# A change to a kernel

A Trainium2 kernel in raw Bass. Each change is traced through the code before it is run; then its result is given, and at the end why.

## The inputs

From the reference program:

~~~python
kernel_name = 'mk_xattn_seq_d4_seqx_r8_913f70'
~~~

The reference program's inputs, by name, type and shape:

~~~text
x: float32 [4, 512, 128]
ctx_2048: float32 [4, 77, 256]
mask_S_fk1: float32 [512]
mask_S_fk0: float32 [512]
L0_xattn_Wq: float32 [128, 1024]
L0_xattn_Wk: float32 [256, 1024]
L0_xattn_Wv: float32 [256, 1024]
L0_xattn_Wo: float32 [1024, 128]
L0_xattn_bo: float32 [128]
L0_xattn_token_indices_A: int32 [2]
L0_xattn_token_indices_B: int32 [2]
L1_xattn_wq: float32 [128, 128]
L1_xattn_wk: float32 [256, 32]
L1_xattn_wv: float32 [256, 32]
L1_xattn_wo: float32 [128, 128]
L1_xattn_norm_w: float32 [128]
L2_xattn_Wq: float32 [128, 1024]
L2_xattn_Wk: float32 [256, 1024]
L2_xattn_Wv: float32 [256, 1024]
L2_xattn_Wo: float32 [1024, 128]
L2_xattn_bo: float32 [128]
L2_xattn_token_indices_A: int32 [2]
L2_xattn_token_indices_B: int32 [2]
L3_xattn_Wq: float32 [128, 1024]
L3_xattn_Wk: float32 [256, 1024]
L3_xattn_Wv: float32 [256, 1024]
L3_xattn_Wo: float32 [1024, 128]
L3_xattn_bo: float32 [128]
L3_xattn_token_indices_A: int32 [2]
L3_xattn_token_indices_B: int32 [2]
~~~

## The kernel

This version passes the check below. Parts that the changes do not touch are left out, as marked.

~~~python
from contextlib import ExitStack
import concourse.bass as bass
from concourse import mybir
F32 = mybir.dt.float32
F32R = mybir.dt.float32r
I32 = mybir.dt.int32
ALU = mybir.AluOpType
ACT = mybir.ActivationFunctionType
AX = mybir.AxisListType
LAYERS = 4
BATCH, SEQ, C = 4, 512, 128
KEYS, CTX = 77, 256
HEADS, HDIM = 16, 64
INNER = HEADS * HDIM
P = 128
TILES = BATCH * SEQ // P
TPB = SEQ // P
HK = HEADS * KEYS
BK = BATCH * KEYS
CHUNKS = [(c * P, min(P, HK - c * P)) for c in range((HK + P - 1) // P)]
NCHUNK = len(CHUNKS)
LAST_ROWS = CHUNKS[-1][1]
KC = CTX // P
PAIRS = INNER // P
SUPPRESS = 20.0
NORMED, NORM_EPS = 1, 1e-5
NORMED_HDIM, NORMED_GROUPS = C // HEADS, 4
RING = 4
MARKED = 4
PIECE = 512
WRING = 6
SCORE_COLS = [(0, 512), (512, 512), (1024, HK - 1024)]
FIRST_SLOT_BANK, OUT_BANK = 3, 7
def pieces(l):
    many = [0] if l == NORMED else [0, 1, 2, 3]
    return ([("wk", i) for i in many] + [("wq", i) for i in range(2)] + [("wv", i) for i in many]
            + [("wo", i) for i in range(2)])
PIECES = [(l, name, i) for l in range(LAYERS) for name, i in pieces(l)]
PIECE_AT = {piece: n for n, piece in enumerate(PIECES)}
SPLIT = [piece for piece in PIECES if piece[1] != "wo"]
SPLIT_BY_VECTOR = [(0, "wk", 1), (0, "wk", 3), (0, "wq", 1)]
def cols_of(l, name):
    return 2 * P if l == NORMED and name in ("wk", "wv") else PIECE
def k_pair(l, c):
    return 0 if l == NORMED else c // 2
def k_unit(l, c):
    return 0 if l == NORMED else c
def paired(l):
    return l == LAYERS - 1
def outs(l):
    return [(t, 2) for t in range(0, TILES, 2)] if paired(l) else [(t, 4) for t in range(0, TILES, 4)]
def out_parts(l):
    n = 2 if paired(l) else 4
    return [(NCHUNK * i // n, NCHUNK * (i + 1) // n) for i in range(n)]
def tile_step(l, s, first=(), late=()):
    steps = list(first)
    if 0 <= s + 3 < TILES:
        steps += [("scores", l, s + 3)]
    if 0 <= s < TILES:
        steps += [("turn", l, s)]
    steps += list(late)
    if 0 <= s + 3 < TILES:
        steps += [("shift", l, s + 3), ("exp", l, s + 3)]
    if 0 <= s + 2 < TILES:
        steps += [("sum", l, s + 2)]
    return steps
def out_step(l, n):
    each = len(out_parts(l))
    return [("out", l, n)] + ([("residual", l, n // each)] if n % each == each - 1 else [])
def split(l, *names):
    return [("split", l, (name, i)) for name, i in names if (name, i) in pieces(l)]
def k_steps(l, p):
    return [("k", l, p)] if p <= k_pair(l, PAIRS - 1) else []
def v_steps(l, p):
    return [("v", l, p)] if p <= k_pair(l, PAIRS - 1) else []
def next_k(l, s):
    if l == LAYERS:
        return []
    return {1: split(l, ("wk", 0), ("wk", 1)), 3: split(l, ("wk", 2)), 5: split(l, ("wk", 3)) + [("ctx", l, 0)],
            6: k_steps(l, 0), 7: split(l, ("wq", 0)), 8: k_steps(l, 1), 9: split(l, ("wq", 1)), 10: k_steps(l, 2),
            11: split(l, ("wv", 0)), 12: k_steps(l, 3)}.get(s, [])
def m_steps(l, *cs):
    return [("m", l, c) for c in cs]
def w_steps(l, *cs):
    return [("w", l, c) for c in cs]
def head_of(l):
    before = [out_step(l - 1, n) for n in range(12, 16)] if l >= 1 else [[]] * 4
    steps = tile_step(l, -3, v_steps(l, 0) + split(l, ("wv", 2))) + before[0]
    steps += tile_step(l, -2, v_steps(l, 1) + split(l, ("wv", 3))) + before[1]
    steps += tile_step(l, -1, v_steps(l, 2) + v_steps(l, 3)) + before[2]
    steps += tile_step(l, 0, w_steps(l, 0, 1, 2, 3)) + before[3]
    return steps
def body_of(l):
    steps = []
    vw = {1: w_steps(l, 4, 5, 6, 7) + [("vw", l, BATCH), ("vw", l, 0)], 2: [("vw", l, 1)], 3: [("vw", l, 2)],
          4: [("vw", l, 3)]}
    for s in range(1, 13):
        steps += tile_step(l, s, vw.get(s, []) + next_k(l + 1, s))
        if s >= 4:
            steps += out_step(l, s - 4)
    return steps
def tail_of(l):
    steps = tile_step(l, 13, m_steps(l + 1, 0, 1, 2, 3) + split(l + 1, ("wv", 1))) + out_step(l, 9)
    steps += tile_step(l, 14, m_steps(l + 1, 4, 5)) + out_step(l, 10)
    steps += tile_step(l, 15, m_steps(l + 1, 6, 7)) + out_step(l, 11)
    return steps
def last_out(n):
    each = len(out_parts(LAYERS - 1))
    return out_step(LAYERS - 1, n) + ([("final", LAYERS - 1, n // each)] if n % each == each - 1 else [])
def last_body():
    l, steps, n = LAYERS - 1, [], 0
    vw = {1: w_steps(l, 4, 5, 6, 7) + [("vw", l, BATCH), ("vw", l, 0)], 2: [("vw", l, 1)], 3: [("vw", l, 2)],
          4: [("vw", l, 3)]}
    for s in range(1, 16):
        steps += tile_step(l, s, vw.get(s, []))
        while n < 16 and n <= s - 4 + max(0, s - 12) and 2 * (n // 2) + 1 < s:
            steps += last_out(n)
            n += 1
    for n in range(n, 16):
        steps += last_out(n)
    return steps
FIRST = (split(0, ("wk", 0)) + [("ctx", 0, 0)] + split(0, ("wk", 1)) + k_steps(0, 0) + split(0, ("wk", 2))
         + k_steps(0, 1) + split(0, ("wk", 3), ("wq", 0)) + k_steps(0, 2) + [("marks", 0, 0)] + split(0, ("wq", 1))
         + m_steps(0, 0, 1) + k_steps(0, 3) + [("x", 0, 0)] + m_steps(0, 2, 3) + [("x", 0, 1)] + m_steps(0, 4, 5)
         + split(0, ("wv", 0)) + [("x", 0, 2)] + m_steps(0, 6, 7) + split(0, ("wv", 1)) + [("x", 0, 3)])
SCHEDULE = FIRST + head_of(0)
for at_layer in range(LAYERS - 1):
    SCHEDULE = SCHEDULE + body_of(at_layer) + tail_of(at_layer) + head_of(at_layer + 1)
SCHEDULE = SCHEDULE + last_body()
if NORMED >= 1:
    with_sums = []
    for done in SCHEDULE:
        with_sums += [done, ("sums", NORMED, done[2])] if done[:2] == ("residual", NORMED - 1) else [done]
    SCHEDULE = with_sums
COUNT = {}
for done in SCHEDULE:
    COUNT[done[0]] = COUNT.get(done[0], 0) + 1
    COUNT[done] = COUNT[done[0]]
def nth(name, l, n):
    return COUNT[name, l, n]
SLOTS = {"ctx": 1, "k": 1, "m": 1, "v": 1, "w": 1, "vw": 1, "turn": 2, "sums": 1, "final": 1}
BANKS = {"ctx": (2,), "k": (2,), "m": (2,), "v": (2,), "w": (2,), "vw": (2,), "turn": (2, 1), "sums": (1,), "final": (1,)}
FREED_BY_DVE = ("ctx", "k", "m")
SLOT, FULL, BY_ACT, BY_DVE, FREED = {}, {}, {}, {}, []
full = by_act = by_dve = 0
for step in SCHEDULE:
    for i in range(SLOTS.get(step[0], 0)):
        key = (*step, i)
        SLOT[key] = len(FREED)
        full += 1 if step[0] in ("k", "v") and step[1] == NORMED else BANKS[step[0]][i]
        FULL[key] = full
        if not (step[0] == "final" and step[2] % 2):
            by_act += 1
            BY_ACT[key] = by_act
        if step[0] in FREED_BY_DVE or step[0] == "final" and step[2] % 2:
            by_dve += 1
            BY_DVE[key] = by_dve
        FREED.append(("dve", by_dve) if key in BY_DVE else ("act", by_act))
def build(nc, x, ctx, w, vectors, idx, ranks, out):
    with ExitStack() as stack:
        def sb(name, shape, dt=F32):
            return stack.enter_context(nc.sbuf_tensor(name, shape, dt))
        def lent(name, shape, dt=F32):
            with nc.sbuf_tensor(name, shape, dt) as tensor:
                return tensor
        def sem(name):
            return stack.enter_context(nc.semaphore(name))
        ps = stack.enter_context(nc.psum_tensor("ps", [P, 8, 512], F32))
        scores_ps = ps[:, 0:3].rearrange("p a n -> p (a n)")[:, 0:HK]
        vectors_sb = sb("vectors_sb", [P, P + LAYERS + 2 + 2 * TPB])
        ident_sb = vectors_sb[:, 0:P]
        bo_sb = vectors_sb[:, P:P + LAYERS]
        norm_w = vectors_sb[:, P + LAYERS:P + LAYERS + 1]
        mask_sb = vectors_sb[:, P + LAYERS + 2:].rearrange("p (s j) -> p s j", j=TPB)
        xsq = sb("xsq", [P, SEQ])
        xT = sb("xT", [P, BATCH, SEQ])
        xT_hi = sb("xT_hi", [P, BATCH, SEQ], F32R)
# ... lines 178 to 183 left out
        ctx_sb = sb("ctx_sb", [KEYS, BATCH, CTX])
        ctx_hi = sb("ctx_hi", [P, KC, BK], F32R)
        ctx_lo = sb("ctx_lo", [P, KC, BK], F32R)
        w_sb = lent("w_sb", [P, WRING, PIECE])
        w_lo = sb("w_lo", [P, WRING, PIECE], F32R)
        w_hi = sb("w_hi", [P, WRING, PIECE], F32R)
        m_hi = sb("m_hi", [P, BATCH, HEADS, KEYS], F32R)
        m_lo = sb("m_lo", [P, BATCH, HEADS, KEYS], F32R)
        vwT = lent("vwT", [P, BATCH, HEADS, KEYS])
        kT_hi = sb("kT_hi", [P, PAIRS, BK], F32R)
        kT_lo = sb("kT_lo", [P, PAIRS, BK], F32R)
        vw = sb("vw", [P, BATCH, NCHUNK, C])
# ... lines 196 to 198 left out
        tot = sb("tot", [P, RING, HEADS])
        rec = sb("rec", [P, RING, HEADS])
        pT = sb("pT", [P, 2, NCHUNK, SEQ])
        out_sb = sb("out_sb", [P, TILES // 2, 2 * C])
        used = [0]
        def scratch(*shape):
            size = 1
            for n in shape:
                size *= n
            at = used[0]
            used[0] += size
            flat = pT[0:KEYS, 1].rearrange("p c n -> p (c n)")[:, at:at + size]
            if len(shape) == 1:
                return flat
            names = "abc"[:len(shape)]
            return flat.rearrange(f"p ({' '.join(names)}) -> p {' '.join(names)}", **dict(zip(names, shape)))
        side_bias = sb("side_bias", [P, 2, TPB])
        in_place = sb("in_place", [P, LAYERS, 2, MARKED])
# ... lines 217 to 219 left out
        key_sb = ranks_sb[:, 0:2]
        keys_sb = ranks_sb[:, 2:2 + KEYS]
        before_sb = ranks_sb[:, 2 + KEYS:2 + 2 * KEYS]
        upto_sb = ranks_sb[:, 2 + 2 * KEYS:]
# ... lines 224 to 229 left out
        marked = scratch(LAYERS)
        plain = scratch(LAYERS)
        rank = scratch(3, LAYERS)
        sides = scratch(LAYERS, 2, MARKED)
        key_ones = scratch(P)
        order = sb("order", [KEYS, LAYERS, KEYS])
        s_idx, s_const, s_ctx, s_x = sem("s_idx"), sem("s_const"), sem("s_ctx"), sem("s_x")
        s_load = [sem(f"s_load{i}") for i in range(WRING)]
        s_stored = sem("s_stored")
        s_zero, s_half, s_setup = sem("s_zero"), sem("s_half"), sem("s_setup")
        s_marked, s_cum_mm, s_order = sem("s_marked"), sem("s_cum_mm"), sem("s_order")
        s_sides, s_ind_mm, s_ind = sem("s_sides"), sem("s_ind_mm"), sem("s_ind")
        s_bias = sem("s_bias")
        s_whi, s_wlo, s_wlo_dve = sem("s_whi"), sem("s_wlo"), sem("s_wlo_dve")
        s_full, s_act, s_dve = sem("s_full"), sem("s_act"), sem("s_dve")
        s_xhi, s_xlo = sem("s_xhi"), sem("s_xlo")
# ... lines 246 to 251 left out
        def by_head(ap):
            return ap.rearrange("p (h k) -> p h k", k=KEYS)
        def slot_banks(step, l, n, i=0):
            return FIRST_SLOT_BANK + 2 * (SLOT[step, l, n, i] % 2)
        def piece_slot(l, name, i):
            return PIECE_AT[l, name, i] % WRING
        def halves(w_part, l, name, i):
            at = w_part[:, piece_slot(l, name, i), 0:cols_of(l, name)]
            return at.rearrange("p (k n) -> p k n", k=KC)
        def by_pair(w_part, l, name, c):
            return w_part[:, piece_slot(l, name, c // 4), c % 4 * C:(c % 4 + 1) * C]
        def run(does):
            for name, l, n in SCHEDULE:
                if name in does:
                    does[name](l, n)
        def x_cols(l, g):
            t, n = outs(l)[g]
            return t // TPB, slice(t % TPB * P, (t % TPB + n) * P)
        def residuals(l, t):
            g = [i for i, (first, n) in enumerate(outs(l)) if first <= t < first + n][0]
            return nth("residual", l, g)
        @block.sync
# ... lines 274 to 298 left out
        def _(pe):
            def keep_warm(n):
                for _ in range(n):
                    nc.tensor.matmul(ps[:, OUT_BANK], xsq[:, 0:P], xsq[:], start=True, stop=True)
            def take(step, l, n, i=0):
                at = SLOT[step, l, n, i]
                if at >= 2:
                    by, count = FREED[at - 2]
                    pe.wait_ge(s_dve if by == "dve" else s_act, count)
                return slot_banks(step, l, n, i)
            def wait_split(l, name, i):
                piece = (l, name, i)
                if piece in SPLIT_BY_VECTOR:
                    pe.wait_ge(s_wlo_dve, SPLIT_BY_VECTOR.index(piece) + 1)
                else:
                    pe.wait_ge(s_wlo, len([p for p in SPLIT[:SPLIT.index(piece) + 1] if p not in SPLIT_BY_VECTOR]))
            pe.wait_ge(s_zero, 1)
            keep_warm(2)
            pe.wait_ge(s_idx, 32)
            pe.wait_ge(s_marked, 1)
            nc.tensor.matmul(ps[0:KEYS, 0, 0:LAYERS], before_sb, marked, start=True, stop=True)
            nc.tensor.matmul(ps[0:KEYS, 0, LAYERS:2 * LAYERS], upto_sb, marked, start=True, stop=True).then_inc(s_cum_mm, 1)
            keep_warm(2)
            def marks(l, _):
                pe.wait_ge(s_sides, 1)
                pe.wait_ge(s_half, 1)
                nc.tensor.matmul(ps[:, 1, 0:LAYERS * 2 * MARKED], key_ones, sides.rearrange("p l s j -> p (l s j)"),
                                 start=True, stop=True).then_inc(s_ind_mm, 1)
            def turn_ctx(l, _):
                bank = take("ctx", l, 0)
                if l == 0:
                    pe.wait_ge(s_order, 1)
                    pe.wait_ge(s_ctx, 16)
                for kc in range(KC):
                    for b in range(BATCH):
                        mm = nc.tensor.matmul(ps[:, bank + kc, b * KEYS:(b + 1) * KEYS], ctx_sb[:, b, kc * P:(kc + 1) * P],
                                              order[:, l], start=True, stop=True)
                    mm.then_inc(s_full, 1)
            def context_product(bank, l, name, p, u):
                hi, lo = halves(w_hi, l, name, p), halves(w_lo, l, name, p)
                at = slice(u * P, (u + 1) * P)
                passes = [(part[:, kc, at], context[:, kc])
                          for kc in range(KC) for part, context in ((hi, ctx_hi), (hi, ctx_lo), (lo, ctx_hi))]
                for n, (part, context) in enumerate(passes):
                    mm = nc.tensor.matmul(ps[:, bank + u, 0:BK], part, context, start=(n == 0), stop=(n == len(passes) - 1))
                mm.then_inc(s_full, 1)
# ... lines 345 to 356 left out
            def m(l, c):
                bank = take("m", l, c)
                pe.wait_ge(s_dve, BY_DVE["k", l, k_pair(l, c), 0])
                if c % 4 == 0:
                    wait_split(l, "wq", c // 4)
                q_hi, q_lo, n = by_pair(w_hi, l, "wq", c), by_pair(w_lo, l, "wq", c), k_unit(l, c)
                for step, (q, kT) in enumerate(((q_hi, kT_hi), (q_hi, kT_lo), (q_lo, kT_hi))):
                    for i in range(2):
                        rows = slice(HDIM * i, HDIM * i + HDIM)
                        mm = nc.tensor.matmul(ps[:, bank + i, 0:BK], q[rows], kT[rows, n], start=(step == 0), stop=(step == 2))
                        if step == 2:
                            mm.then_inc(s_full, 1)
            def w_(l, c):
                bank = take("w", l, c)
                if c % 4 == 0:
                    at = PIECE_AT[l, "wo", c // 4]
                    pe.wait_ge(s_load[at % WRING], 16 * (at // WRING + 1))
                pe.wait_ge(s_act, BY_ACT["v", l, k_pair(l, c), 0])
                for i in range(2):
                    rows = slice(HDIM * i, HDIM * i + HDIM)
                    nc.tensor.matmul(ps[:, bank + i, 0:BK], by_pair(w_sb, l, "wo", c)[rows], vT[rows, k_unit(l, c)],
                                     start=True, stop=True).then_inc(s_full, 1)
            def turn_vw(l, b):
                bank = take("vw", l, b)
                pe.wait_ge(s_act, BY_ACT["w", l, PAIRS - 1, 0])
                if b < BATCH:
                    flat = vwT[:, b].rearrange("p h k -> p (h k)")
                    for c in range(8):
                        mm = nc.tensor.transpose(ps[:, bank + c // 4, c % 4 * P:(c % 4 + 1) * P],
                                                 flat[:, c * P:(c + 1) * P], ident_sb)
                        if c % 4 == 3:
                            mm.then_inc(s_full, 1)
                else:
                    for i in range(2 * BATCH):
                        at, rows = CHUNKS[8 + i % 2]
                        flat = vwT[:, i // 2].rearrange("p h k -> p (h k)")
                        mm = nc.tensor.transpose(ps[0:rows, bank + i // 4, i % 4 * P:(i % 4 + 1) * P],
                                                 flat[:, at:at + rows], ident_sb)
                        if i % 4 == 3:
                            mm.then_inc(s_full, 1)
            def scores(l, t):
                b, j = t // TPB, t % TPB
                if t == 0:
                    pe.wait_ge(s_dve, BY_DVE["m", l, PAIRS - 1, 0])
                if j == 0:
                    pe.wait_ge(s_xlo, l * BATCH + b + 1)
                if l * TILES + t >= 1:
                    pe.wait_ge(s_shift, l * TILES + t)
                hi, lo = xT_hi[:, b, j * P:(j + 1) * P], xT_lo[:, b, j * P:(j + 1) * P]
                flat_hi, flat_lo = (m_[:, b].rearrange("p h k -> p (h k)") for m_ in (m_hi, m_lo))
                for bank, (at, n) in enumerate(SCORE_COLS):
                    for step, (x_, m_) in enumerate(((hi, flat_hi), (hi, flat_lo), (lo, flat_hi))):
                        mm = nc.tensor.matmul(ps[:, bank, 0:n], x_, m_[:, at:at + n], start=(step == 0), stop=(step == 2))
                mm.then_inc(s_scores, 1)
            def turn(l, t):
                pe.wait_ge(s_prob, l * TILES + t + 1)
# ... lines 413 to 423 left out
            def output(l, n):
# ... lines 425 to 428 left out
                if part == 0:
                    pe.wait_ge(s_act, max(BY_ACT["turn", l, t + tiles - 1, 1], BY_ACT["vw", l, b, 0]))
                    if nth("residual", l, g) >= 2:
                        pe.wait_ge(s_resid, nth("residual", l, g) - 1)
                for c in range(*parts[part]):
                    rows = CHUNKS[c][1]
                    mm = nc.tensor.matmul(ps[:, OUT_BANK, 0:tiles * P], vw[0:rows, b, c],
                                          pT[0:rows, b % 2, c, j * P:(j + tiles) * P],
# ... lines 437 to 456 left out
        def _(act):
            act.dma_start(ranks_sb, ranks).then_inc(s_idx, 16)
            act.dma_start(ctx_sb[:], ctx).then_inc(s_ctx, 16)
            def split_w(l, piece):
                name, i = piece
                at, cols = PIECE_AT[l, name, i], cols_of(l, name)
                act.wait_ge(s_load[at % WRING], 16 * (at // WRING + 1))
                nc.scalar.copy(w_hi[:, at % WRING, 0:cols], w_sb[:, at % WRING, 0:cols]).then_inc(s_whi, 1)
            def turn_ctx(l, _):
                bank = slot_banks("ctx", l, 0)
                act.wait_ge(s_full, FULL["ctx", l, 0, 0])
                nc.scalar.copy(ctx_hi[:], ps[:, bank:bank + 2, 0:BK]).then_inc(s_act, 1)
            def k(l, p):
# ... lines 470 to 478 left out
            def two_heads(tensor, c):
                return tensor[:, :, 2 * c:2 * c + 2].rearrange("p b h k -> p h b k")
            def m(l, c):
                bank = slot_banks("m", l, c)
                act.wait_ge(s_full, FULL["m", l, c, 0])
                both = ps[:, bank:bank + 2, 0:BK].rearrange("p h (b k) -> p h b k", k=KEYS)
                if l == NORMED:
                    if c == 0:
                        act.wait_ge(s_const, 16)
                    nc.scalar.activation(two_heads(m_hi, c), both, ACT.Copy, scale=norm_w).then_inc(s_act, 1)
                else:
                    nc.scalar.copy(two_heads(m_hi, c), both).then_inc(s_act, 1)
            def w_(l, c):
                bank = slot_banks("w", l, c)
                act.wait_ge(s_full, FULL["w", l, c, 0])
                nc.scalar.copy(two_heads(vwT, c), ps[:, bank:bank + 2, 0:BK].rearrange("p h (b k) -> p h b k", k=KEYS)
                               ).then_inc(s_act, 1)
# ... lines 496 to 526 left out
            def first_x(_, b):
                act.wait_ge(s_x, 16 * BATCH)
                nc.scalar.copy(xT_hi[:, b], xT[:, b]).then_inc(s_xhi, 1)
# ... lines 530 to 551 left out
        def _(dve):
            done = [0]
            def chain(ins):
                done[0] += 1
                ins.then_inc(s_setup, 1)
                dve.wait_ge(s_setup, done[0])
# ... lines 558 to 568 left out
            nc.vector.tensor_tensor(marked, in_a, in_b, ALU.add).then_inc(s_marked, 1)
            dve.wait_ge(s_marked, 1)
            chain(nc.vector.tensor_scalar(plain, marked, -1.0, 1.0, ALU.mult, ALU.add))
            dve.wait_ge(s_cum_mm, 1)
            nc.vector.tensor_tensor(rank[:, 0], ps[0:KEYS, 0, 0:LAYERS], marked, ALU.mult)
            chain(nc.vector.scalar_tensor_tensor(rank[:, 1], ps[0:KEYS, 0, LAYERS:2 * LAYERS], key_sb[:, 0:1], plain,
                                                 ALU.add, ALU.mult))
            chain(nc.vector.tensor_tensor(rank[:, 2], rank[:, 0], rank[:, 1], ALU.add))
            for l in range(LAYERS):
# ... lines 578 to 585 left out
            chain(nc.vector.tensor_scalar(side_bias[:], mask_sb, 1.0, SUPPRESS * HDIM ** 0.5, ALU.subtract, ALU.mult))
            def marks(_, n):
                dve.wait_ge(s_ind_mm, 1)
                nc.vector.tensor_copy(in_place[:].rearrange("p l s j -> p (l s j)"), ps[:, 1, 0:LAYERS * 2 * MARKED]
                                      ).then_inc(s_ind, 1)
                dve.wait_ge(s_ind, 1)
                wide = [P, LAYERS, TPB, MARKED]
                for side, to in ((0, bias_a), (1, bias)):
                    last = nc.vector.tensor_tensor(to[:], side_bias[:, side].unsqueeze(1).unsqueeze(3).to_broadcast(wide),
                                                   in_place[:, :, side].unsqueeze(2).to_broadcast(wide), ALU.mult)
                last.then_inc(s_bias, 1)
                dve.wait_ge(s_bias, 1)
                nc.vector.tensor_tensor(bias[:], bias[:], bias_a[:], ALU.add).then_inc(s_bias, 1)
# ... lines 599 to 605 left out
            def turn_ctx(l, _):
                bank = slot_banks("ctx", l, 0)
                dve.wait_ge(s_act, BY_ACT["ctx", l, 0, 0])
                nc.vector.tensor_tensor(ctx_lo[:], ps[:, bank:bank + 2, 0:BK], ctx_hi[:].bitcast(F32), ALU.subtract
                                        ).then_inc(s_dve, 1)
# ... lines 611 to 616 left out
            def m(l, c):
                bank = slot_banks("m", l, c)
                dve.wait_ge(s_act, BY_ACT["m", l, c, 0])
                if l == NORMED:
                    for i in range(2):
                        last = nc.vector.scalar_tensor_tensor(
                            m_lo[:, :, 2 * c + i], ps[:, bank + i, 0:BK].rearrange("p (b k) -> p b k", k=KEYS), norm_w,
                            m_hi[:, :, 2 * c + i].bitcast(F32), ALU.mult, ALU.subtract)
                    last.then_inc(s_dve, 1)
                else:
                    hi, lo = (m_[:, :, 2 * c:2 * c + 2].rearrange("p b h k -> p h b k") for m_ in (m_hi, m_lo))
                    nc.vector.tensor_tensor(lo, ps[:, bank:bank + 2, 0:BK].rearrange("p h (b k) -> p h b k", k=KEYS),
                                            hi.bitcast(F32), ALU.subtract).then_inc(s_dve, 1)
            def shift(l, t):
                n = l * TILES + t
                dve.wait_ge(s_scores, n + 1)
                by_heads = by_head(scores_ps)
                if l != NORMED:
                    if l == 0 and t == 0:
                        dve.wait_ge(s_bias, 2)
                    places = by_heads[:, :, 0:MARKED]
                    nc.vector.tensor_tensor(places, places, bias[:, l, t % TPB].unsqueeze(1).to_broadcast(
                        [P, HEADS, MARKED]), ALU.add).then_inc(s_biased, 1)
                    dve.wait_ge(s_biased, nth("shift", l, t) - (TILES if l > NORMED else 0))
                nc.vector.tensor_reduce(mx[:, t % RING], by_heads, AX.X, ALU.max).then_inc(s_max, 1)
                if t >= RING:
                    dve.wait_ge(s_full, FULL["turn", l, t - RING, 1])
                elif l >= 1:
                    dve.wait_ge(s_full, FULL["turn", l - 1, TILES - RING + t, 1])
                dve.wait_ge(s_max, n + 1)
                nc.vector.tensor_tensor(by_head(prob[:, t % RING]), by_heads,
                                        mx[:, t % RING].unsqueeze(2).to_broadcast([P, HEADS, KEYS]), ALU.subtract
                                        ).then_inc(s_shift, 1)
# ... lines 650 to 674 left out
        def _(pool):
# ... lines 676 to 679 left out
            def split_w(l, piece):
                if (l, *piece) in SPLIT_BY_VECTOR:
                    return
                at, cols = PIECE_AT[(l, *piece)] % WRING, cols_of(l, piece[0])
                pool.wait_ge(s_whi, nth("split", l, piece))
                nc.gpsimd.tensor_tensor(w_lo[:, at, 0:cols], w_sb[:, at, 0:cols], w_hi[:, at, 0:cols].bitcast(F32),
                                        ALU.subtract).then_inc(s_wlo, 1)
            def first_x(_, b):
                pool.wait_ge(s_xhi, b + 1)
                nc.gpsimd.tensor_tensor(xT_lo[:, b], xT[:, b], xT_hi[:, b].bitcast(F32), ALU.subtract).then_inc(s_xlo, 1)
            def split_x(l, g):
                if l == LAYERS - 1:
                    return
# ... lines 693 to 698 left out
            def normalise(l, t):
                pool.wait_ge(s_rec, l * TILES + t + 1)
                nc.gpsimd.tensor_tensor(by_head(prob[:, t % RING]), by_head(prob[:, t % RING]),
                                        rec[:, t % RING].unsqueeze(2).to_broadcast([P, HEADS, KEYS]),
                                        ALU.mult).then_inc(s_prob, 1)
            run({"split": split_w, "x": first_x, "residual": split_x, "sums": sums, "sum": normalise})
def lay_out(inputs):
    import numpy as np
    big = ("L0_xattn_", None, "L2_xattn_", "L3_xattn_")
# ... lines 708 to 710 left out
    def row(half, c, i):
        return HDIM * half + NORMED_HDIM * (c // NORMED_GROUPS) + i
# ... lines 713 to 744 left out
    bo = np.stack([a[name + "bo"] if name else np.zeros((C,), np.float32) for name in big], axis=1)
    none = np.full((2,), -1000, np.int32)
    rows = [np.concatenate([a[name + "token_indices_A"], a[name + "token_indices_B"]] if name else [none, none])
            for name in big]
    d["idx"] = np.broadcast_to(np.stack(rows).astype(np.int32), (KEYS, LAYERS, 4))
    masks = np.stack([a["mask_S_fk1"], a["mask_S_fk0"]]).reshape(2, TPB, P).transpose(2, 0, 1)
    d["vectors"] = np.concatenate([np.eye(P, dtype=np.float32), bo, a["L1_xattn_norm_w"][:, None],
                                   np.zeros((P, 1), np.float32), masks.reshape(P, -1)], axis=1)
    at = np.arange(KEYS, dtype=np.float32)
    d["ranks"] = np.concatenate([np.stack([at, at - KEYS], axis=1), np.broadcast_to(at, (KEYS, KEYS)),
                                 (at[:, None] < at[None, :]), (at[:, None] >= at[None, :])], axis=1).astype(np.float32)
    return d
def kernel(**inputs):
# ... lines 758 to 762 left out
    for name, value in lay_out(inputs).items():
        value = np.ascontiguousarray(value)
        arrays[f"in_{name}"] = value
        aps[name] = nc.dram_tensor(f"in_{name}", value.shape, mybir.dt.from_np(value.dtype), kind="ExternalInput").ap()
    out = nc.dram_tensor("out_x", (BATCH, SEQ, C), F32, kind="ExternalOutput").ap()
# ... lines 768 to 771 left out
~~~

## The check

Each version is built for the chip and then run in the instruction-level simulator with its race detector on. The run must end, and the outputs must be finite and agree with the reference within bounds. A version can fail by a data race, a semaphore race, a deadlock, NaN or inf, wrong values, a read of memory that it has not written, or a refusal by the build. The simulator fills memory that was never written with NaN and refuses most reads of bytes that still belong to an earlier tile.

## Change 1, to the kernel above

~~~diff
--- before.py
+++ after.py
@@ -28,9 +28,9 @@
 RING = 4
 MARKED = 4
 PIECE = 512
-WRING = 6
+WRING = 5
 SCORE_COLS = [(0, 512), (512, 512), (1024, HK - 1024)]
-FIRST_SLOT_BANK, OUT_BANK = 3, 7
+SETUP_BANK, OUT_BANK = 2, 7
 def pieces(l):
     many = [0] if l == NORMED else [0, 1, 2, 3]
     return ([("wk", i) for i in many] + [("wq", i) for i in range(2)] + [("wv", i) for i in many]
@@ -38,7 +38,7 @@
 PIECES = [(l, name, i) for l in range(LAYERS) for name, i in pieces(l)]
 PIECE_AT = {piece: n for n, piece in enumerate(PIECES)}
 SPLIT = [piece for piece in PIECES if piece[1] != "wo"]
-SPLIT_BY_VECTOR = [(0, "wk", 1), (0, "wk", 3), (0, "wq", 1)]
+SPLIT_BY_VECTOR = [(0, "wk", 1), (0, "wk", 3)]
 def cols_of(l, name):
     return 2 * P if l == NORMED and name in ("wk", "wv") else PIECE
 def k_pair(l, c):
@@ -50,88 +50,74 @@
 def outs(l):
     return [(t, 2) for t in range(0, TILES, 2)] if paired(l) else [(t, 4) for t in range(0, TILES, 4)]
 def out_parts(l):
-    n = 2 if paired(l) else 4
-    return [(NCHUNK * i // n, NCHUNK * (i + 1) // n) for i in range(n)]
-def tile_step(l, s, first=(), late=()):
-    steps = list(first)
-    if 0 <= s + 3 < TILES:
-        steps += [("scores", l, s + 3)]
-    if 0 <= s < TILES:
-        steps += [("turn", l, s)]
-    steps += list(late)
-    if 0 <= s + 3 < TILES:
-        steps += [("shift", l, s + 3), ("exp", l, s + 3)]
-    if 0 <= s + 2 < TILES:
-        steps += [("sum", l, s + 2)]
+    at = [0, 2, 5, 7, 10] if paired(l) else [0, 1, 2, 3, 5, 6, 7, 8, 10]
+    return list(zip(at, at[1:]))
+def only(name, l, *ns):
+    has = {"split": lambda n: n in pieces(l), "k": lambda n: n <= k_pair(l, PAIRS - 1), "v": lambda n: n <= k_pair(l, PAIRS - 1)}
+    return [(name, l, n) for n in ns if name not in has or has[name](n)]
+def products(l, s):
+    if l == 0:
+        first = {-3: only("v", l, 0, 1), -2: only("v", l, 2, 3), -1: only("w", l, 0, 1, 2, 3), 0: only("w", l, 4, 5, 6, 7)}
+        if s <= 0:
+            return first.get(s, [])
+    return {-11: [("ctx", l, 0)], -10: only("k", l, 0), -9: only("k", l, 1, 2), -8: only("m", l, 0, 1),
+            -7: only("k", l, 3) + only("m", l, 2), -6: only("m", l, 3, 4), -5: only("m", l, 5, 6),
+            -4: only("m", l, 7) + only("v", l, 0), -3: only("v", l, 1, 2), -2: only("v", l, 3) + only("w", l, 0),
+            -1: only("w", l, 1, 2), 0: only("w", l, 3, 4), 1: only("w", l, 5, 6) if l else [],
+            2: (only("w", l, 7) if l else []) + only("vw", l, 0), 3: only("vw", l, 1, 2), 4: only("vw", l, BATCH, 3)
+            }.get(s, [])
+SPLIT_AT = {-16: ("wk", 0), -15: ("wk", 1), -14: ("wk", 2), -13: ("wk", 3), -12: ("wq", 0), -9: ("wq", 1),
+            -8: ("wv", 0), -7: ("wv", 1), -6: ("wv", 2), -5: ("wv", 3)}
+def extras(t):
+    steps = []
+    for l in range(LAYERS):
+        s = t - l * TILES
+        if l >= 1 or s >= -3:
+            steps += products(l, s)
+            if s in SPLIT_AT:
+                steps += only("split", l, SPLIT_AT[s])
+            if l == NORMED and SPLIT_AT.get(s + 1, ("", 0))[0] == "wq":
+                steps += [("scale", l, SPLIT_AT[s + 1])]
     return steps
-def out_step(l, n):
-    each = len(out_parts(l))
-    return [("out", l, n)] + ([("residual", l, n // each)] if n % each == each - 1 else [])
-def split(l, *names):
-    return [("split", l, (name, i)) for name, i in names if (name, i) in pieces(l)]
-def k_steps(l, p):
-    return [("k", l, p)] if p <= k_pair(l, PAIRS - 1) else []
-def v_steps(l, p):
-    return [("v", l, p)] if p <= k_pair(l, PAIRS - 1) else []
-def next_k(l, s):
-    if l == LAYERS:
-        return []
-    return {1: split(l, ("wk", 0), ("wk", 1)), 3: split(l, ("wk", 2)), 5: split(l, ("wk", 3)) + [("ctx", l, 0)],
-            6: k_steps(l, 0), 7: split(l, ("wq", 0)), 8: k_steps(l, 1), 9: split(l, ("wq", 1)), 10: k_steps(l, 2),
-            11: split(l, ("wv", 0)), 12: k_steps(l, 3)}.get(s, [])
-def m_steps(l, *cs):
-    return [("m", l, c) for c in cs]
-def w_steps(l, *cs):
-    return [("w", l, c) for c in cs]
-def head_of(l):
-    before = [out_step(l - 1, n) for n in range(12, 16)] if l >= 1 else [[]] * 4
-    steps = tile_step(l, -3, v_steps(l, 0) + split(l, ("wv", 2))) + before[0]
-    steps += tile_step(l, -2, v_steps(l, 1) + split(l, ("wv", 3))) + before[1]
-    steps += tile_step(l, -1, v_steps(l, 2) + v_steps(l, 3)) + before[2]
-    steps += tile_step(l, 0, w_steps(l, 0, 1, 2, 3)) + before[3]
-    return steps
-def body_of(l):
+def tile(name, t):
+    return [(name, t // TILES, t % TILES)] if 0 <= t < LAYERS * TILES else []
+LAST = LAYERS - 1
+def outputs(t):
+    if t < 4:
+        return [], []
+    l, s = divmod(t - 4, TILES)
+    at = [(l, 2 * s), (l, 2 * s + 1)]
+    if t >= LAST * TILES + 13:
+        s = t - LAST * TILES
+        at = [(LAST, n) for n in {13: range(18, 22), 14: range(22, 24), 15: range(24, 28), 16: range(28, 32)}[s]]
     steps = []
-    vw = {1: w_steps(l, 4, 5, 6, 7) + [("vw", l, BATCH), ("vw", l, 0)], 2: [("vw", l, 1)], 3: [("vw", l, 2)],
-          4: [("vw", l, 3)]}
-    for s in range(1, 13):
-        steps += tile_step(l, s, vw.get(s, []) + next_k(l + 1, s))
-        if s >= 4:
-            steps += out_step(l, s - 4)
-    return steps
-def tail_of(l):
-    steps = tile_step(l, 13, m_steps(l + 1, 0, 1, 2, 3) + split(l + 1, ("wv", 1))) + out_step(l, 9)
-    steps += tile_step(l, 14, m_steps(l + 1, 4, 5)) + out_step(l, 10)
-    steps += tile_step(l, 15, m_steps(l + 1, 6, 7)) + out_step(l, 11)
-    return steps
-def last_out(n):
-    each = len(out_parts(LAYERS - 1))
-    return out_step(LAYERS - 1, n) + ([("final", LAYERS - 1, n // each)] if n % each == each - 1 else [])
-def last_body():
-    l, steps, n = LAYERS - 1, [], 0
-    vw = {1: w_steps(l, 4, 5, 6, 7) + [("vw", l, BATCH), ("vw", l, 0)], 2: [("vw", l, 1)], 3: [("vw", l, 2)],
-          4: [("vw", l, 3)]}
-    for s in range(1, 16):
-        steps += tile_step(l, s, vw.get(s, []))
-        while n < 16 and n <= s - 4 + max(0, s - 12) and 2 * (n // 2) + 1 < s:
-            steps += last_out(n)
-            n += 1
-    for n in range(n, 16):
-        steps += last_out(n)
-    return steps
-FIRST = (split(0, ("wk", 0)) + [("ctx", 0, 0)] + split(0, ("wk", 1)) + k_steps(0, 0) + split(0, ("wk", 2))
-         + k_steps(0, 1) + split(0, ("wk", 3), ("wq", 0)) + k_steps(0, 2) + [("marks", 0, 0)] + split(0, ("wq", 1))
-         + m_steps(0, 0, 1) + k_steps(0, 3) + [("x", 0, 0)] + m_steps(0, 2, 3) + [("x", 0, 1)] + m_steps(0, 4, 5)
-         + split(0, ("wv", 0)) + [("x", 0, 2)] + m_steps(0, 6, 7) + split(0, ("wv", 1)) + [("x", 0, 3)])
-SCHEDULE = FIRST + head_of(0)
-for at_layer in range(LAYERS - 1):
-    SCHEDULE = SCHEDULE + body_of(at_layer) + tail_of(at_layer) + head_of(at_layer + 1)
-SCHEDULE = SCHEDULE + last_body()
-if NORMED >= 1:
-    with_sums = []
-    for done in SCHEDULE:
-        with_sums += [done, ("sums", NORMED, done[2])] if done[:2] == ("residual", NORMED - 1) else [done]
-    SCHEDULE = with_sums
+    for l, n in at:
+        each, part = divmod(n, len(out_parts(l)))
+        steps.append([("out", l, n)])
+        if part == len(out_parts(l)) - 1:
+            steps[-1] += [("residual", l, each)]
+        if l == LAST and n >= 4 and part == 2:
+            steps[-1] += [("final", l, each - 1)]
+        if l == LAST and n == 31:
+            steps[-1] += [("final", l, each)]
+        if l == NORMED - 1 and n >= 8 and part == 2:
+            steps[-1] += [("sums", NORMED, each - 1)]
+        if l == NORMED and n == 2:
+            steps[-1] += [("sums", NORMED, BATCH - 1)]
+    return steps[0], sum(steps[1:], [])
+def step_of(t):
+    first, rest = outputs(t)
+    steps = tile("scores", t + 3)
+    steps += tile("turn", t) + first + tile("shift", t + 3) + extras(t) + tile("exp", t + 3)
+    return steps + tile("sum", t + 2) + rest
+FIRST = (only("split", 0, ("wk", 0), ("wk", 1), ("wk", 2)) + [("ctx", 0, 0)] + only("split", 0, ("wk", 3)) + only("k", 0, 0)
+         + only("split", 0, ("wq", 0)) + only("k", 0, 1) + [("marks", 0, 0)] + only("m", 0, 0, 1) + only("split", 0, ("wq", 1))
+         + only("k", 0, 2) + [("x", 0, 0)] + only("m", 0, 2, 3) + only("k", 0, 3) + only("m", 0, 4, 5)
+         + only("split", 0, ("wv", 0)) + only("m", 0, 6, 7) + [("x", 0, 1)]
+         + only("split", 0, ("wv", 1), ("wv", 2)) + [("x", 0, 2)] + only("split", 0, ("wv", 3)) + [("x", 0, 3)])
+SCHEDULE = FIRST
+for at_tile in range(-3, LAYERS * TILES + 1):
+    SCHEDULE = SCHEDULE + step_of(at_tile)
 COUNT = {}
 for done in SCHEDULE:
     COUNT[done[0]] = COUNT.get(done[0], 0) + 1
@@ -141,12 +127,18 @@
 SLOTS = {"ctx": 1, "k": 1, "m": 1, "v": 1, "w": 1, "vw": 1, "turn": 2, "sums": 1, "final": 1}
 BANKS = {"ctx": (2,), "k": (2,), "m": (2,), "v": (2,), "w": (2,), "vw": (2,), "turn": (2, 1), "sums": (1,), "final": (1,)}
 FREED_BY_DVE = ("ctx", "k", "m")
-SLOT, FULL, BY_ACT, BY_DVE, FREED = {}, {}, {}, {}, []
+BANK, BEFORE, FULL, BY_ACT, BY_DVE, LAST_USE = {}, {}, {}, {}, {}, {}
+free_banks = [0, 3, 5]
 full = by_act = by_dve = 0
 for step in SCHEDULE:
+    if step[0] == "scores" and 0 in free_banks:
+        free_banks.remove(0)
     for i in range(SLOTS.get(step[0], 0)):
         key = (*step, i)
-        SLOT[key] = len(FREED)
+        BANK[key] = free_banks.pop(0)
+        free_banks.append(BANK[key])
+        BEFORE[key] = LAST_USE.get(BANK[key])
+        LAST_USE[BANK[key]] = key
         full += 1 if step[0] in ("k", "v") and step[1] == NORMED else BANKS[step[0]][i]
         FULL[key] = full
         if not (step[0] == "final" and step[2] % 2):
@@ -155,7 +147,6 @@
         if step[0] in FREED_BY_DVE or step[0] == "final" and step[2] % 2:
             by_dve += 1
             BY_DVE[key] = by_dve
-        FREED.append(("dve", by_dve) if key in BY_DVE else ("act", by_act))
 def build(nc, x, ctx, w, vectors, idx, ranks, out):
     with ExitStack() as stack:
         def sb(name, shape, dt=F32):
@@ -167,11 +158,11 @@
             return stack.enter_context(nc.semaphore(name))
         ps = stack.enter_context(nc.psum_tensor("ps", [P, 8, 512], F32))
         scores_ps = ps[:, 0:3].rearrange("p a n -> p (a n)")[:, 0:HK]
-        vectors_sb = sb("vectors_sb", [P, P + LAYERS + 2 + 2 * TPB])
+        vectors_sb = sb("vectors_sb", [P, P + LAYERS + C + 2 * TPB])
         ident_sb = vectors_sb[:, 0:P]
         bo_sb = vectors_sb[:, P:P + LAYERS]
-        norm_w = vectors_sb[:, P + LAYERS:P + LAYERS + 1]
-        mask_sb = vectors_sb[:, P + LAYERS + 2:].rearrange("p (s j) -> p s j", j=TPB)
+        norm_w = vectors_sb[:, P + LAYERS:P + LAYERS + C]
+        mask_sb = vectors_sb[:, P + LAYERS + C:].rearrange("p (s j) -> p s j", j=TPB)
         xsq = sb("xsq", [P, SEQ])
         xT = sb("xT", [P, BATCH, SEQ])
         xT_hi = sb("xT_hi", [P, BATCH, SEQ], F32R)
@@ -186,9 +177,10 @@
         ctx_lo = sb("ctx_lo", [P, KC, BK], F32R)
         w_sb = lent("w_sb", [P, WRING, PIECE])
         w_lo = sb("w_lo", [P, WRING, PIECE], F32R)
+        out_sb = lent("out_sb", [P, TILES // 2, 2 * C])
         w_hi = sb("w_hi", [P, WRING, PIECE], F32R)
-        m_hi = sb("m_hi", [P, BATCH, HEADS, KEYS], F32R)
-        m_lo = sb("m_lo", [P, BATCH, HEADS, KEYS], F32R)
+        m_hi = sb("m_hi", [P, BATCH + 1, HEADS, KEYS], F32R)
+        m_lo = sb("m_lo", [P, BATCH + 1, HEADS, KEYS], F32R)
         vwT = lent("vwT", [P, BATCH, HEADS, KEYS])
         kT_hi = sb("kT_hi", [P, PAIRS, BK], F32R)
         kT_lo = sb("kT_lo", [P, PAIRS, BK], F32R)
@@ -199,7 +191,6 @@
         tot = sb("tot", [P, RING, HEADS])
         rec = sb("rec", [P, RING, HEADS])
         pT = sb("pT", [P, 2, NCHUNK, SEQ])
-        out_sb = sb("out_sb", [P, TILES // 2, 2 * C])
         used = [0]
         def scratch(*shape):
             size = 1
@@ -239,7 +230,7 @@
         s_zero, s_half, s_setup = sem("s_zero"), sem("s_half"), sem("s_setup")
         s_marked, s_cum_mm, s_order = sem("s_marked"), sem("s_cum_mm"), sem("s_order")
         s_sides, s_ind_mm, s_ind = sem("s_sides"), sem("s_ind_mm"), sem("s_ind")
-        s_bias = sem("s_bias")
+        s_bias, s_scaled = sem("s_bias"), sem("s_scaled")
         s_whi, s_wlo, s_wlo_dve = sem("s_whi"), sem("s_wlo"), sem("s_wlo_dve")
         s_full, s_act, s_dve = sem("s_full"), sem("s_act"), sem("s_dve")
         s_xhi, s_xlo = sem("s_xhi"), sem("s_xlo")
@@ -252,7 +243,7 @@
         def by_head(ap):
             return ap.rearrange("p (h k) -> p h k", k=KEYS)
         def slot_banks(step, l, n, i=0):
-            return FIRST_SLOT_BANK + 2 * (SLOT[step, l, n, i] % 2)
+            return BANK[step, l, n, i]
         def piece_slot(l, name, i):
             return PIECE_AT[l, name, i] % WRING
         def halves(w_part, l, name, i):
@@ -267,6 +258,10 @@
         def x_cols(l, g):
             t, n = outs(l)[g]
             return t // TPB, slice(t % TPB * P, (t % TPB + n) * P)
+        def place(l, b):
+            return b if l % 2 else BATCH - 1 - b
+        def places(l):
+            return slice(l % 2, l % 2 + BATCH)
         def residuals(l, t):
             g = [i for i, (first, n) in enumerate(outs(l)) if first <= t < first + n][0]
             return nth("residual", l, g)
@@ -301,10 +296,11 @@
                 for _ in range(n):
                     nc.tensor.matmul(ps[:, OUT_BANK], xsq[:, 0:P], xsq[:], start=True, stop=True)
             def take(step, l, n, i=0):
-                at = SLOT[step, l, n, i]
-                if at >= 2:
-                    by, count = FREED[at - 2]
-                    pe.wait_ge(s_dve if by == "dve" else s_act, count)
+                before = BEFORE[step, l, n, i]
+                if before in BY_DVE:
+                    pe.wait_ge(s_dve, BY_DVE[before])
+                elif before:
+                    pe.wait_ge(s_act, BY_ACT[before])
                 return slot_banks(step, l, n, i)
             def wait_split(l, name, i):
                 piece = (l, name, i)
@@ -316,13 +312,13 @@
             keep_warm(2)
             pe.wait_ge(s_idx, 32)
             pe.wait_ge(s_marked, 1)
-            nc.tensor.matmul(ps[0:KEYS, 0, 0:LAYERS], before_sb, marked, start=True, stop=True)
-            nc.tensor.matmul(ps[0:KEYS, 0, LAYERS:2 * LAYERS], upto_sb, marked, start=True, stop=True).then_inc(s_cum_mm, 1)
+            nc.tensor.matmul(ps[0:KEYS, SETUP_BANK, 0:LAYERS], before_sb, marked, start=True, stop=True)
+            nc.tensor.matmul(ps[0:KEYS, SETUP_BANK, LAYERS:2 * LAYERS], upto_sb, marked, start=True, stop=True).then_inc(s_cum_mm, 1)
             keep_warm(2)
             def marks(l, _):
                 pe.wait_ge(s_sides, 1)
                 pe.wait_ge(s_half, 1)
-                nc.tensor.matmul(ps[:, 1, 0:LAYERS * 2 * MARKED], key_ones, sides.rearrange("p l s j -> p (l s j)"),
+                nc.tensor.matmul(ps[:, SETUP_BANK, 0:LAYERS * 2 * MARKED], key_ones, sides.rearrange("p l s j -> p (l s j)"),
                                  start=True, stop=True).then_inc(s_ind_mm, 1)
             def turn_ctx(l, _):
                 bank = take("ctx", l, 0)
@@ -331,9 +327,11 @@
                     pe.wait_ge(s_ctx, 16)
                 for kc in range(KC):
                     for b in range(BATCH):
-                        mm = nc.tensor.matmul(ps[:, bank + kc, b * KEYS:(b + 1) * KEYS], ctx_sb[:, b, kc * P:(kc + 1) * P],
+                        mm = nc.tensor.matmul(ps[:, bank + kc, place(l, b) * KEYS:(place(l, b) + 1) * KEYS], ctx_sb[:, b, kc * P:(kc + 1) * P],
                                               order[:, l], start=True, stop=True)
                     mm.then_inc(s_full, 1)
+                if l == 0:
+                    keep_warm(1)
             def context_product(bank, l, name, p, u):
                 hi, lo = halves(w_hi, l, name, p), halves(w_lo, l, name, p)
                 at = slice(u * P, (u + 1) * P)
@@ -380,7 +378,7 @@
                 bank = take("vw", l, b)
                 pe.wait_ge(s_act, BY_ACT["w", l, PAIRS - 1, 0])
                 if b < BATCH:
-                    flat = vwT[:, b].rearrange("p h k -> p (h k)")
+                    flat = vwT[:, place(l, b)].rearrange("p h k -> p (h k)")
                     for c in range(8):
                         mm = nc.tensor.transpose(ps[:, bank + c // 4, c % 4 * P:(c % 4 + 1) * P],
                                                  flat[:, c * P:(c + 1) * P], ident_sb)
@@ -389,7 +387,7 @@
                 else:
                     for i in range(2 * BATCH):
                         at, rows = CHUNKS[8 + i % 2]
-                        flat = vwT[:, i // 2].rearrange("p h k -> p (h k)")
+                        flat = vwT[:, place(l, i // 2)].rearrange("p h k -> p (h k)")
                         mm = nc.tensor.transpose(ps[0:rows, bank + i // 4, i % 4 * P:(i % 4 + 1) * P],
                                                  flat[:, at:at + rows], ident_sb)
                         if i % 4 == 3:
@@ -403,7 +401,8 @@
                 if l * TILES + t >= 1:
                     pe.wait_ge(s_shift, l * TILES + t)
                 hi, lo = xT_hi[:, b, j * P:(j + 1) * P], xT_lo[:, b, j * P:(j + 1) * P]
-                flat_hi, flat_lo = (m_[:, b].rearrange("p h k -> p (h k)") for m_ in (m_hi, m_lo))
+                at_batch = l % 2 + place(l, b)
+                flat_hi, flat_lo = (m_[:, at_batch].rearrange("p h k -> p (h k)") for m_ in (m_hi, m_lo))
                 for bank, (at, n) in enumerate(SCORE_COLS):
                     for step, (x_, m_) in enumerate(((hi, flat_hi), (hi, flat_lo), (lo, flat_hi))):
                         mm = nc.tensor.matmul(ps[:, bank, 0:n], x_, m_[:, at:at + n], start=(step == 0), stop=(step == 2))
@@ -430,6 +429,8 @@
                     pe.wait_ge(s_act, max(BY_ACT["turn", l, t + tiles - 1, 1], BY_ACT["vw", l, b, 0]))
                     if nth("residual", l, g) >= 2:
                         pe.wait_ge(s_resid, nth("residual", l, g) - 1)
+                if parts[part][1] == NCHUNK:
+                    pe.wait_ge(s_act, BY_ACT["vw", l, BATCH, 0])
                 for c in range(*parts[part]):
                     rows = CHUNKS[c][1]
                     mm = nc.tensor.matmul(ps[:, OUT_BANK, 0:tiles * P], vw[0:rows, b, c],
@@ -460,7 +461,10 @@
             def split_w(l, piece):
                 name, i = piece
                 at, cols = PIECE_AT[l, name, i], cols_of(l, name)
-                act.wait_ge(s_load[at % WRING], 16 * (at // WRING + 1))
+                if l == NORMED and name == "wq":
+                    act.wait_ge(s_scaled, nth("scale", l, piece))
+                else:
+                    act.wait_ge(s_load[at % WRING], 16 * (at // WRING + 1))
                 nc.scalar.copy(w_hi[:, at % WRING, 0:cols], w_sb[:, at % WRING, 0:cols]).then_inc(s_whi, 1)
             def turn_ctx(l, _):
                 bank = slot_banks("ctx", l, 0)
@@ -482,12 +486,7 @@
                 bank = slot_banks("m", l, c)
                 act.wait_ge(s_full, FULL["m", l, c, 0])
                 both = ps[:, bank:bank + 2, 0:BK].rearrange("p h (b k) -> p h b k", k=KEYS)
-                if l == NORMED:
-                    if c == 0:
-                        act.wait_ge(s_const, 16)
-                    nc.scalar.activation(two_heads(m_hi, c), both, ACT.Copy, scale=norm_w).then_inc(s_act, 1)
-                else:
-                    nc.scalar.copy(two_heads(m_hi, c), both).then_inc(s_act, 1)
+                nc.scalar.copy(two_heads(m_hi[:, places(l)], c), both).then_inc(s_act, 1)
             def w_(l, c):
                 bank = slot_banks("w", l, c)
                 act.wait_ge(s_full, FULL["w", l, c, 0])
@@ -570,8 +569,8 @@
             dve.wait_ge(s_marked, 1)
             chain(nc.vector.tensor_scalar(plain, marked, -1.0, 1.0, ALU.mult, ALU.add))
             dve.wait_ge(s_cum_mm, 1)
-            nc.vector.tensor_tensor(rank[:, 0], ps[0:KEYS, 0, 0:LAYERS], marked, ALU.mult)
-            chain(nc.vector.scalar_tensor_tensor(rank[:, 1], ps[0:KEYS, 0, LAYERS:2 * LAYERS], key_sb[:, 0:1], plain,
+            nc.vector.tensor_tensor(rank[:, 0], ps[0:KEYS, SETUP_BANK, 0:LAYERS], marked, ALU.mult)
+            chain(nc.vector.scalar_tensor_tensor(rank[:, 1], ps[0:KEYS, SETUP_BANK, LAYERS:2 * LAYERS], key_sb[:, 0:1], plain,
                                                  ALU.add, ALU.mult))
             chain(nc.vector.tensor_tensor(rank[:, 2], rank[:, 0], rank[:, 1], ALU.add))
             for l in range(LAYERS):
@@ -586,7 +585,7 @@
             chain(nc.vector.tensor_scalar(side_bias[:], mask_sb, 1.0, SUPPRESS * HDIM ** 0.5, ALU.subtract, ALU.mult))
             def marks(_, n):
                 dve.wait_ge(s_ind_mm, 1)
-                nc.vector.tensor_copy(in_place[:].rearrange("p l s j -> p (l s j)"), ps[:, 1, 0:LAYERS * 2 * MARKED]
+                nc.vector.tensor_copy(in_place[:].rearrange("p l s j -> p (l s j)"), ps[:, SETUP_BANK, 0:LAYERS * 2 * MARKED]
                                       ).then_inc(s_ind, 1)
                 dve.wait_ge(s_ind, 1)
                 wide = [P, LAYERS, TPB, MARKED]
@@ -617,16 +616,9 @@
             def m(l, c):
                 bank = slot_banks("m", l, c)
                 dve.wait_ge(s_act, BY_ACT["m", l, c, 0])
-                if l == NORMED:
-                    for i in range(2):
-                        last = nc.vector.scalar_tensor_tensor(
-                            m_lo[:, :, 2 * c + i], ps[:, bank + i, 0:BK].rearrange("p (b k) -> p b k", k=KEYS), norm_w,
-                            m_hi[:, :, 2 * c + i].bitcast(F32), ALU.mult, ALU.subtract)
-                    last.then_inc(s_dve, 1)
-                else:
-                    hi, lo = (m_[:, :, 2 * c:2 * c + 2].rearrange("p b h k -> p h b k") for m_ in (m_hi, m_lo))
-                    nc.vector.tensor_tensor(lo, ps[:, bank:bank + 2, 0:BK].rearrange("p h (b k) -> p h b k", k=KEYS),
-                                            hi.bitcast(F32), ALU.subtract).then_inc(s_dve, 1)
+                both = ps[:, bank:bank + 2, 0:BK].rearrange("p h (b k) -> p h b k", k=KEYS)
+                hi, lo = (m_[:, places(l), 2 * c:2 * c + 2].rearrange("p b h k -> p h b k") for m_ in (m_hi, m_lo))
+                nc.vector.tensor_tensor(lo, both, hi.bitcast(F32), ALU.subtract).then_inc(s_dve, 1)
             def shift(l, t):
                 n = l * TILES + t
                 dve.wait_ge(s_scores, n + 1)
@@ -684,6 +676,14 @@
                 pool.wait_ge(s_whi, nth("split", l, piece))
                 nc.gpsimd.tensor_tensor(w_lo[:, at, 0:cols], w_sb[:, at, 0:cols], w_hi[:, at, 0:cols].bitcast(F32),
                                         ALU.subtract).then_inc(s_wlo, 1)
+            def scale_w(l, piece):
+                at = PIECE_AT[(l, *piece)]
+                if piece[1] == 0:
+                    pool.wait_ge(s_const, 16)
+                pool.wait_ge(s_load[at % WRING], 16 * (at // WRING + 1))
+                rows = w_sb[:, at % WRING].rearrange("p (c n) -> p c n", n=C)
+                nc.gpsimd.tensor_tensor(rows, rows, norm_w.unsqueeze(1).to_broadcast([P, PIECE // C, C]), ALU.mult
+                                        ).then_inc(s_scaled, 1)
             def first_x(_, b):
                 pool.wait_ge(s_xhi, b + 1)
                 nc.gpsimd.tensor_tensor(xT_lo[:, b], xT[:, b], xT_hi[:, b].bitcast(F32), ALU.subtract).then_inc(s_xlo, 1)
@@ -701,7 +701,7 @@
                 nc.gpsimd.tensor_tensor(by_head(prob[:, t % RING]), by_head(prob[:, t % RING]),
                                         rec[:, t % RING].unsqueeze(2).to_broadcast([P, HEADS, KEYS]),
                                         ALU.mult).then_inc(s_prob, 1)
-            run({"split": split_w, "x": first_x, "residual": split_x, "sums": sums, "sum": normalise})
+            run({"split": split_w, "scale": scale_w, "x": first_x, "residual": split_x, "sums": sums, "sum": normalise})
 def lay_out(inputs):
     import numpy as np
     big = ("L0_xattn_", None, "L2_xattn_", "L3_xattn_")
@@ -748,8 +748,7 @@
             for name in big]
     d["idx"] = np.broadcast_to(np.stack(rows).astype(np.int32), (KEYS, LAYERS, 4))
     masks = np.stack([a["mask_S_fk1"], a["mask_S_fk0"]]).reshape(2, TPB, P).transpose(2, 0, 1)
-    d["vectors"] = np.concatenate([np.eye(P, dtype=np.float32), bo, a["L1_xattn_norm_w"][:, None],
-                                   np.zeros((P, 1), np.float32), masks.reshape(P, -1)], axis=1)
+    d["vectors"] = np.concatenate([np.eye(P, dtype=np.float32), bo, np.broadcast_to(a["L1_xattn_norm_w"], (P, C)), masks.reshape(P, -1)], axis=1)
     at = np.arange(KEYS, dtype=np.float32)
     d["ranks"] = np.concatenate([np.stack([at, at - KEYS], axis=1), np.broadcast_to(at, (KEYS, KEYS)),
                                  (at[:, None] < at[None, :]), (at[:, None] >= at[None, :])], axis=1).astype(np.float32)
~~~

### Trace

1. Hunks in order.
 - `WRING` 6 to 5: `w_sb`, `w_lo`, `w_hi`, `s_load`.
 - `SETUP_BANK` 2 replaces setup banks 0 and 1. `(0, "wq", 1)` leaves the Vector split list.
 - The schedule is rewritten, with finer `out_parts`, a new "scale" step, and `vw` BATCH moved late.
 - PSUM slots: `free_banks = [0, 3, 5]`, `BEFORE`, `BANK`.
 - `norm_w` becomes [P, C]; `out_sb` becomes lent before `w_hi`; `m_hi`/`m_lo` gain a fifth batch place.
 - `s_scaled`, `place`, `places` are new. PE gets an extra `keep_warm(1)` and a BATCH wait in `output`.
 - ACT and DVE `m` lose the norm scale; Pool gains `scale_w`; `vectors` is relaid.

2. Ring of 5: does any load wait for a consumer scheduled behind it? Layer 0 pieces are 0..11.
 - wq1 (5) takes slot 0 after `k(0,0)`, which precedes its split in FIRST. wv0 (6) follows `k(0,1)`, wv2 (8) follows `k(0,3)`, wv3 (9) follows `m(0,3)`. All precede.
 - Middle: layer 2 wq1 is piece 23, slot 3, previously piece 18 (wk0), used at s=-10; split at -9. wv0 (24) follows wk1, used at -9, split at -8. wv2 (26) follows wk3, used at -7, split at -6. wv3 (27) follows wq0, whose last user is `m` 3 at -6, split at -5.
 - Last: layer 3 wk3 (33) follows layer 2 wo0, used through `w` 4-group start at its s=0; split at its s=3. wq0 (34) follows wo1, last used at s=2, split at s=4.
 No cycle here. The load waits themselves are in the left-out sync block.

3. PSUM slots before scores. FIRST takes ctx, k0, k1, m0, m1, k2, m2, m3, k3, m4, m5, m6, m7 on banks 0, 3, 5, 0, 3, 5, 0, 3, 5, 0, 3, 5, 0. Thus m7 holds banks 0-1 when `scores(0,0)` wants them. `pe.wait_ge(s_dve, BY_DVE["m", l, PAIRS - 1, 0])` waits for the DVE read of m7, itself after the ACT read. Then `free_banks.remove(0)` leaves [3, 5]. Bank 2 holds the marks result; DVE copies it before its `m` work, so the same wait covers it.

4. Slot reuse: `take` waits for `BEFORE`, the last user of the same bank, through BY_DVE or BY_ACT. DVE-freed steps read after ACT, so one wait covers both. Counts rise in schedule order on one engine each. First use has None, which is not in BY_DVE and is false.

5. Fifth place in `m_hi`. Layer 0 batch b is at 3-b; layer 1 at 1+b. `m(1,0)` comes at step 8 and writes places 1..4. Batch 2 of layer 0 is at place 1: is it still needed? Its last tile, 11, is `scores` at step 8, issued before the extras; later scores use batch 3 at place 0. ACT writes only after `s_full` from the later matmul, and the Trainium skill's TensorE page says matmuls complete in program order. Layer 1 to 2: batch 3 sits at 4, layer 2 writes 0..3, same step. Layer 2 to 3 repeats the first case. Values: ctx columns go to `place(l, b)`, `m` goes to `places(l)`, scores read `l % 2 + place(l, b)`, and `turn_vw` reads `place`. They agree.

6. The name `places` is also a local inside `shift`; DVE `m` is another function, so it sees the outer one.

7. Scale of layer 1. `m` output partition is the column of wq, so scaling columns in each C group by `norm_w` equals the former per-partition scale. Scale steps are at s=-13 and -10, splits at -12 and -9. Pool waits `s_load` and `s_const`, then increments `s_scaled` to 1, 2; ACT waits 1, 2 via `nth("scale", l, piece)`; Pool's subtraction waits `s_whi`, after that. All operands are SBUF. The host writes the weight over P rows by C columns, and the mask offset moves too, from `P + LAYERS + 2` to `P + LAYERS + C`.

8. `vw` reuse. `vw(l,0)` is at s=2 and `vw(l,1)`, `vw(l,2)` at s=3, while out(l-1) n=24..31, batch 3, runs at s=0..3. Disjoint. BATCH and 3 write at s=4, after n=31 at s=3. Then `out(l,7)` (chunks 8 to 10) comes at s=7, behind the new BATCH wait; in the paired layer part 3 is chunks 7 to 10 at s=5. Part 0 waits `vw(l,b)`, present at s=2.

9. Output loops. Batch g uses n=8g..8g+7 in steps 4g+4..4g+7; `turn` 4g+8, reusing `pT[b % 2]`, is in the next step. Last layer: step 12 gives 16, 17; step 13 gives 18..21; 14 gives 22, 23; 15 gives 24..27; 16 gives 28..31. Group 7 needs tiles 14, 15, turned by step 15. The loop ends at 64, which is s=16. Finals 0..6 fall at n=6, 10, ..., 30, and 7 at n=31. Complete.

10. Sums: 0, 1, 2 at n=10, 18, 26, and 3 at layer 1's n=2, step 21; `scores(1,12)` is at step 25. `residual(1,0)` comes at n=7, later. No count goes backwards. The bodies are left out.

11. `out_sb` lent: 8192 bytes over `w_hi` of 10240. First final is at step 55; the last `w_hi` readers are Pool's split and PE's `v(3,3)` at step 46, and PE waits for that split. The out matmuls come after, and the final waits on them. Is `vwT` similarly safe over `kT_hi`/`kT_lo`? `m(l,7)` at -4 precedes `w(l,0)` at -2; `k(l+1,0)` at s=6 follows the last `vw` at s=4. Any overlap reaching `vw` depends on the allocator, so stays unsettled.

12. Deadlock through the new step order: `shift(t+3)` needs `turn(t-1)`, an earlier step; `turn(t)` needs `sum(t)`, step t-2; `m` 7 at s=-4 precedes `scores(l,0)` at -3. PE never waits for a later entry. Space: about 10360 bytes added and 12288 removed, a shrink.

13. No printed line gives a fault. The riskiest access is ACT's write of `m_hi[:, places(l)]` beside live scores, closed by `act.wait_ge(s_full, FULL["m", l, c, 0])` with scores issued first in the step. Remaining risk lies in hidden waits that the new order might outrun. The forecast is a pass.

Verdict before the run: it passes the check (chance of passing: 78 in 100).

### Result

The version passed the check. It also gave the right result on a Trainium2 chip.

## Why change 1 passed

A near version failed with a data race:

~~~text
RaceCondition: Single-core race (core 0)
WRITE(vw) without proper synchronization with prior op READ(vw) which is PE instruction #774, but this WRITE is only synchronized with PE instructions through #773.
Prior Instruction I-1146 :  PE Matmult out=[dt.float32@ps_set+3584:[[4096, 128], [1, 512]]] in=[dt.float32@pT_set+9216:[[10240, 128], [1, 512]], dt.float32@vw_set+4864:[[5120, 128], [1, 128]]] start_tensor_calc=False stop_tensor_calc=False tile_size=(128, 128) tile_position=(0, 0) 
Current Instruction I-3297 : ACT TensorCopy wait:S[s_full]>=163 out=[dt.float32@vw_set+1024:[[5120, 128], [1280, 4], [1, 128]]] in=[dt.float32@ps_set+1536:[[4096, 128], [256, 4], [1, 128]]] 
~~~

From that version to this one (the hunks that bear on the fault; 7 others are left out):

~~~diff
--- before.py
+++ after.py
@@ -61,9 +61,10 @@
         if s <= 0:
             return first.get(s, [])
-    return {-11: [("ctx", l, 0)], -10: only("k", l, 0), -9: only("k", l, 1), -8: only("k", l, 2) + only("m", l, 0),
-            -7: only("k", l, 3) + only("m", l, 1), -6: only("m", l, 2, 3), -5: only("m", l, 4, 5), -4: only("m", l, 6, 7),
-            -3: only("v", l, 0, 1), -2: only("v", l, 2, 3), -1: only("w", l, 0, 1), 0: only("w", l, 2, 3),
-            1: only("w", l, 4, 5) if l else [], 2: (only("w", l, 6, 7) if l else []), 3: only("vw", l, 0, BATCH),
-            4: only("vw", l, 1, 2), 5: only("vw", l, 3)}.get(s, [])
+    return {-11: [("ctx", l, 0)], -10: only("k", l, 0), -9: only("k", l, 1, 2), -8: only("m", l, 0, 1),
+            -7: only("k", l, 3) + only("m", l, 2), -6: only("m", l, 3, 4), -5: only("m", l, 5, 6),
+            -4: only("m", l, 7) + only("v", l, 0), -3: only("v", l, 1, 2), -2: only("v", l, 3) + only("w", l, 0),
+            -1: only("w", l, 1, 2), 0: only("w", l, 3, 4), 1: only("w", l, 5, 6) if l else [],
+            2: (only("w", l, 7) if l else []) + only("vw", l, 0), 3: only("vw", l, 1, 2), 4: only("vw", l, BATCH, 3)
+            }.get(s, [])
 SPLIT_AT = {-16: ("wk", 0), -15: ("wk", 1), -14: ("wk", 2), -13: ("wk", 3), -12: ("wq", 0), -9: ("wq", 1),
             -8: ("wv", 0), -7: ("wv", 1), -6: ("wv", 2), -5: ("wv", 3)}
@@ -427,4 +430,6 @@
                     if nth("residual", l, g) >= 2:
                         pe.wait_ge(s_resid, nth("residual", l, g) - 1)
+                if parts[part][1] == NCHUNK:
+                    pe.wait_ge(s_act, BY_ACT["vw", l, BATCH, 0])
                 for c in range(*parts[part]):
                     rows = CHUNKS[c][1]
~~~

The riskiest place is the shared write of `vw` for `BATCH`: ACT overwrites chunks 8 and 9 of all four batches at once, while the previous layer's batch 3 may still need them. In `step_of`, `extras(t)` comes before `rest`, and step s=3 of layer l holds `out(l-1, 31)` in `rest`.

The near version had `3: only("vw", l, 0, BATCH)`, so PE issued those transposes before output 31. Its message fits. The read at `vw_set+4864` is 3·1280+1024, batch 3 chunk 8. The write starts at 1024 with `[1280, 4]`. Counting the schedule puts `s_full>=163` at `("vw", 1, BATCH)`: 108 after layer 0, then 19+1+16+4 for products, 3 sums and 12 for four turns. The reader is therefore `out(0, 31)`, behind the awaited transposes.

Here `4: only("vw", l, BATCH, 3)` puts the `BATCH` write one step later, behind output 31; `vw(l,3)` moves from s=5 to s=4, which is also behind it. `s_full` then covers output 31, because matmuls complete in program order (TensorE skill page). In the new order, `if parts[part][1] == NCHUNK:` makes the first reader of chunks 8 and 9 wait for the moved copy.

The original kernel was protected differently: its head finished all sixteen `out(l-1)` steps before `vw` at s=1.

The trace in hindsight. The forecast was right. Step 8 decided it: outputs 24..31 of l-1 run at s=0..3, and `BATCH` and 3 write at s=4. One phrase there is false as a general claim: "Part 0 waits `vw(l,b)`, present at s=2" holds for b=0; b=1 and 2 are at s=3, b=3 at s=4, all still before their outputs. The other counts recompute. Step 13 named the `m_hi` write as riskiest, while the near version's run shows `vw` was. Step 11 rested on a guess about lent storage, steps 2, 10 and 13 partly on left-out loads and bodies; the pass settles those doubts for this version, and the chip result was right.

To carry over. When a software-pipelined schedule moves a write shared by several batches, place it against the previous layer's last reader inside the same step, in the order the step emits its parts, and check that each first reader waits for the moved write.
